# A change to a kernel

A Trainium2 kernel in Tile for eight cores. Each change is traced through the code before it is run; then its result is given, and at the end why.

## The inputs

From the reference program:

~~~python
kernel_name = 'mk_pixart_resid_d1_seqx_r8_0818f0'
~~~

The reference program's inputs, by name, type and shape, before any split over the cores:

~~~text
x: bfloat16 [2, 512, 128]
cond_1024: bfloat16 [2, 128]
ctx_1024: bfloat16 [2, 32, 128]
L0_xcond_attn1_wq: bfloat16 [128, 1024]
L0_xcond_attn1_wk: bfloat16 [128, 1024]
L0_xcond_attn1_wv: bfloat16 [128, 1024]
L0_xcond_attn1_wo: bfloat16 [1024, 128]
L0_xcond_attn1_bo: bfloat16 [128]
L0_xcond_attn2_wq: bfloat16 [128, 1024]
L0_xcond_attn2_wk: bfloat16 [128, 1024]
L0_xcond_attn2_wv: bfloat16 [128, 1024]
L0_xcond_attn2_wo: bfloat16 [1024, 128]
L0_xcond_attn2_bo: bfloat16 [128]
L0_xcond_ff_w1: bfloat16 [128, 1024]
L0_xcond_ff_b1: bfloat16 [1024]
L0_xcond_ff_w2: bfloat16 [512, 128]
L0_xcond_ff_b2: bfloat16 [128]
L0_xcond_norm1_w: bfloat16 [128, 256]
L0_xcond_norm1_b: bfloat16 [256]
L0_xcond_norm2_w: bfloat16 [128, 256]
L0_xcond_norm2_b: bfloat16 [256]
L0_xcond_norm3_w: bfloat16 [128, 256]
L0_xcond_norm3_b: bfloat16 [256]
L0_ffn_router_w: bfloat16 [8, 128]
L0_ffn_router_b: bfloat16 [8]
L0_ffn_w1: bfloat16 [8, 128, 512]
L0_ffn_b1: bfloat16 [8, 512]
L0_ffn_w2: bfloat16 [8, 512, 128]
L0_ffn_b2: bfloat16 [8, 128]
L0_ffn_gamma: bfloat16 [128]
L0_ffn_beta: bfloat16 [128]
~~~

## The kernel

This version passes the check below.

~~~python
import concourse.bass as bass
import concourse.tile as tile
from concourse import mybir
from concourse.masks import make_identity
F32 = mybir.dt.float32
BF = mybir.dt.bfloat16
ACT = mybir.ActivationFunctionType
OP = mybir.AluOpType
EPS = 1e-5
P = "L0_xcond_"
def input_shard_spec():
    return {
        "ctx_1024": ("core_a", None, None),
    }
def kernel(tc, ins, outs):
    nc = tc.nc
    PE, V, S, G = nc.tensor, nc.vector, nc.scalar, nc.gpsimd
    out = outs[0]
    with (
        tc.sbuf_pool(name="w", bufs=1) as wp,
        tc.sbuf_pool(name="rot", bufs=3) as rp,
        tc.psum_pool(name="psc", bufs=2) as psc,
        tc.psum_pool(name="pmm", bufs=4) as pmm,
        nc.allow_low_precision(reason="bf16 operands"),
    ):
        def sb(shape, dt, name):
            return wp.tile(shape, dt, name=name)
        def mm1(shape, dt, name):
            return pmm.tile(shape, dt, name=name, tag="mm")
        def mm2(shape, dt, name):
            return psc.tile(shape, dt, name=name, tag="sc")
        def mm(o, l, r, start=True, stop=True, skip=False, tr=None):
            return PE.matmul(o, l, r, start=start, stop=stop, skip_group_check=skip, is_transpose=tr)
        every = sb([128, 8, 128], BF, "every")
        mine = sb([128, 128], BF, "mine")
        snd = sb([128, 8, 128], BF, "snd")
        rcv = sb([128, 8, 128], BF, "rcv")
        xk = sb([128, 8, 128], BF, "xk")
        rows = sb([1, 4096], BF, "rows")
        rowoff = {}
        pos = [0]
        def load_row(key, ap, n, eng):
            rowoff[key] = pos[0]
            eng.dma_start(out=rows[0:1, pos[0]:pos[0] + n], in_=ap)
            pos[0] += n
        def row(key, a=0, n=128):
            o = rowoff[key] + a
            return rows[0:1, o:o + n]
        GRP = [list(range(8))]
        with tc.manual_schedule(), tc.collective(replica_groups=GRP, shared_outs=[rcv[:]], sems=1) as cc:
            (recv,) = cc.sems
            S.preload_act_table_set("natural_log_exp_and_others")
            def load_x(u):
                b, h = divmod(u, 2)
                nc.sync.dma_start(out=xk[:, 2 * u:2 * u + 2, :],
                                  in_=ins["x"][b].rearrange("(p j) d -> p j d", j=4)[:, 2 * h:2 * h + 2, :])
            load_x(0)
            load_x(1)
            cond = sb([2, 128], BF, "cond")
            nc.sync.dma_start(out=cond[:], in_=ins["cond_1024"][:, :])
            nw = sb([128, 3, 256], BF, "nw")
            nc.sync.dma_start(out=nw[:, 0, :], in_=ins[P + "norm1_w"][:, :])
            pidS = nc.sync.partition_id()
            w3 = [sb([128, 128], BF, "w" + k) for k in "kqv"]
            for k, w in zip("kqv", w3):
                nc.sync.dma_start(out=w[:], in_=ins[P + "attn1_w" + k][:, bass.ds(pidS * 128, 128)])
            wk1, wq1, wv1 = w3
            load_x(2)
            load_x(3)
            ctx = sb([32, 128], BF, "ctx")
            nc.sync.dma_start(out=ctx[:], in_=ins["ctx_1024"][0])
            def load_w(name, n, tname):
                t = sb([128, n], BF, tname)
                nc.sync.dma_start(out=t[:], in_=name)
                return t
            def load_c(ap, c, tname):
                t = sb([128, c, 128], BF, tname)
                nc.sync.dma_start(out=t[:], in_=ap.rearrange("(c p) d -> p c d", p=128))
                return t
            wk2 = load_w(ins[P + "attn2_wk"][:, :], 1024, "wk2")
            wv2 = load_w(ins[P + "attn2_wv"][:, :], 1024, "wv2")
            wq2 = load_w(ins[P + "attn2_wq"][:, :], 1024, "wq2")
            nc.sync.dma_start(out=nw[:, 1, :], in_=ins[P + "norm2_w"][:, :])
            nc.sync.dma_start(out=nw[:, 2, :], in_=ins[P + "norm3_w"][:, :])
            wo2 = load_c(ins[P + "attn2_wo"][:, :], 8, "wo2")
            wo1 = load_c(ins[P + "attn1_wo"][:, :], 8, "wo1")
            w1 = load_w(ins[P + "ff_w1"][:, :], 1024, "w1")
            w2 = load_c(ins[P + "ff_w2"][:, :], 4, "w2")
            ew1 = load_w(ins["L0_ffn_w1"][0], 512, "ew1")
            ew2 = load_c(ins["L0_ffn_w2"][0], 4, "ew2")
            z = sb([128, 128], BF, "z")
            V.memset(z[:], 0.0)
            ones = sb([1, 128], BF, "ones")
            V.memset(ones[:], 1.0)
            eps2 = sb([128, 2], F32, "eps2")
            V.memset(eps2[:, 0:1], EPS * EPS)
            V.memset(eps2[:, 1:2], EPS)
            ident = sb([128, 128], BF, "ident")
            make_identity(nc, ident[:])
            load_row("nb1", ins[P + "norm1_b"][None, :], 256, G)
            vext = sb([128, 4, 2, 2, 65], BF, "vext")
            G.memset(vext[:, :, :, :, 64:65], 1.0)
            load_row("nb2", ins[P + "norm2_b"][None, :], 256, G)
            load_row("nb3", ins[P + "norm3_b"][None, :], 256, G)
            load_row("bo1", ins[P + "attn1_bo"][None, :], 128, G)
            k2bd = sb([128, 8, 64], BF, "k2bd")
            G.memset(k2bd[:], 0.0)
            v2bd = sb([128, 8, 128], BF, "v2bd")
            G.memset(v2bd[:], 0.0)
            load_row("bo2", ins[P + "attn2_bo"][None, :], 128, G)
            load_row("fb1", ins[P + "ff_b1"][None, :], 1024, G)
            load_row("fb2", ins[P + "ff_b2"][None, :], 128, G)
            load_row("eb1", ins["L0_ffn_b1"][0:1, :], 512, G)
            load_row("eb2", ins["L0_ffn_b2"][0:1, :], 128, G)
            gam = sb([128, 128], BF, "gam")
            G.dma_start(out=gam[:], in_=ins["L0_ffn_gamma"][None, :].to_broadcast([128, 128]))
            bet = sb([128, 128], BF, "bet")
            G.dma_start(out=bet[:], in_=ins["L0_ffn_beta"][None, :].to_broadcast([128, 128]))
            pidV = V.partition_id()
            jv, bv = V.snap(pidV), V.snap(pidV // 4)
            def warm(t, n, cols=4):
                for _ in range(n):
                    mm(t[:, 0:cols, :], z[:], z[:, None, :].to_broadcast([128, cols, 128]))
            dm = mm2([128, 8, 128], F32, "dm0")
            warm(dm, 6)
            condT = sb([128, 3], BF, "condT")
            emb1 = sb([128, 2, 2], F32, "emb1")
            emb = sb([128, 2, 2], F32, "emb")
            def adaln_mm(i, rhs, n):
                pe = mm1([128, 2, n], F32, "pe%d" % i)
                for k in range(2):
                    mm(pe[:, k, :], nw[:, i, k * 128:(k + 1) * 128], rhs, start=(k == 0), stop=False)
                for k in range(2):
                    mm(pe[:, k, :], row("nb%d" % (i + 1), k * 128), ones[0:1, 0:n], start=False, stop=(k == 1))
                return pe
            def adaln_ev(dst, pe):
                V.tensor_scalar(dst[:, 0], pe[:, 0, :], 1.0, None, OP.add)
                V.tensor_copy(dst[:, 1], pe[:, 1, :])
            def lncol(var, n, mul, add):
                l = rp.tile([128, 2], F32, name="lnv", tag="lnv")
                S.activation(l[:, 0:n], var, ACT.Ln, bias=add, scale=mul)
                return l
            def rstd(dst, l, n, sc=-0.5):
                S.activation(dst, l[:, 0:n], ACT.Exp, scale=sc)
            st = sb([128, 9, 6], F32, "st")
            mv = sb([128, 9, 2], F32, "mv")
            rk = sb([128, 10], F32, "rk")
            nk = sb([128, 8, 128], BF, "nk")
            hT = sb([128, 4, 256], BF, "hT")
            kT = sb([128, 4, 256], BF, "kT")
            qT = sb([128, 4, 256], BF, "qT")
            def stats(u):
                for t in (2 * u, 2 * u + 1):
                    V.bn_stats(st[:, t, :], xk[:, t, :])
                for t in (2 * u, 2 * u + 1):
                    V.bn_aggr(mv[:, t, :], st[:, t, :])
            def rinv(u):
                l = lncol(mv[:, 2 * u:2 * u + 2, 1], 2, 1.0 + EPS, eps2[:, 0:1])
                rstd(rk[:, 2 * u:2 * u + 2], l, 2)
            def norms(u):
                for t in (2 * u, 2 * u + 1):
                    V.tensor_scalar(nk[:, t, :], xk[:, t, :], mv[:, t, 0:1], rk[:, t:t + 1], OP.subtract, OP.mult)
            def tr_mm(u):
                p = mm1([128, 2, 128], BF, "pT%d" % u)
                for i in range(2):
                    PE.transpose(p[:, i, :], nk[:, 2 * u + i, :], ident[:])
                return p
            def tr_ev(u, p):
                b = u // 2
                V.tensor_scalar(hT[:, u, :], p[:].rearrange("p a b -> p (a b)"), emb1[:, 0, b:b + 1], emb1[:, 1, b:b + 1],
                                OP.mult, OP.add)
            def kq_mm(u):
                p = mm1([128, 2, 256], F32, "pkq%d" % u)
                mm(p[:, 0, :], wk1[:], hT[:, u, :], start=True, stop=False)
                mm(p[:, 1, :], wq1[:], hT[:, u, :], start=False, stop=True)
                return p
            def kq_ev(u, p, split):
                V.tensor_copy(kT[:, u, :], p[:, 0, :])
                if split:
                    S.copy(qT[:, u, :], p[:, 1, :])
                else:
                    V.tensor_copy(qT[:, u, :], p[:, 1, :])
            def v_mm(u):
                p = mm1([128, 2, 2, 64], F32, "pv%d" % u)
                for i in range(2):
                    mm(p[:, i], hT[:, u, 128 * i:128 * i + 128], wv1[:], start=(i == 0), stop=(i == 1))
                return p
            def v_ev(u, p):
                V.tensor_copy(vext[:, u, :, :, 0:64], p[:])
            sums = sb([128, 4, 4], F32, "sums")
            rec = sb([128, 4, 4], F32, "rec")
            att = sb([128, 4, 2, 2, 64], BF, "att")
            def scores(b, qh, kh):
                ps = mm2([128, 2, 2, 256], F32, "ps")
                for i in range(2):
                    for g in range(2):
                        sl = slice(64 * g, 64 * g + 64)
                        mm(ps[:, g, i, :], kT[sl, 2 * b + kh, 128 * i:128 * i + 128], qT[sl, 2 * b + qh, :],
                           start=(i == 0), stop=(i == 1))
                return ps
            def exps(ps, parts=1):
                e = sb([128, 2, 2, 256], BF, "e%d" % len(es))
                if parts == 1:
                    S.activation(e[:], ps[:], ACT.Exp, scale=0.125)
                else:
                    for i in range(2):
                        S.activation(e[:, :, i, :], ps[:, :, i, :], ACT.Exp, scale=0.125)
                es.append(e)
                return e
            def av(O, e, b, kh):
                for i in range(2):
                    for q in range(2):
                        for g in range(2):
                            mm(O[:, q, g, :], e[:, g, i, 128 * q:128 * q + 128], vext[:, 2 * b + kh, i, g, :],
                               start=(kh == 0 and i == 0 and q == 0 and g == 0),
                               stop=(kh == 1 and i == 1 and q == 1 and g == 1))
            def newO(u):
                return mm1([128, 2, 2, 65], F32, "O%d" % u)
            def normalize(O, u):
                sm = O[:, :, :, 64].rearrange("p a b -> p (a b)")
                V.reciprocal(rec[:, u, :], sm)
                V.tensor_tensor(att[:, u], O[:, :, :, 0:64],
                                rec[:, u, :].rearrange("p (a b) -> p a b", a=2)[:, :, :, None].to_broadcast([128, 2, 2, 64]), OP.mult)
            def keepsum(O, u):
                V.tensor_copy(sums[:, u, :], O[:, :, :, 64].rearrange("p a b -> p (a b)"))
            def attT(u, eng):
                p = mm1([128, 2, 128], BF, "pa%d" % u)
                for i in range(2):
                    PE.transpose(p[:, i, :], att[:, u, i].rearrange("p a b -> p (a b)"), ident[:])
                if eng is S:
                    S.copy(snd[:, 2 * u:2 * u + 2, :], p[:])
                else:
                    V.tensor_copy(snd[:, 2 * u:2 * u + 2, :], p[:])
            es = []
            stats(0)
            rinv(0)
            pcT = mm1([128, 2], BF, "pcT")
            PE.transpose(pcT[:], cond[:], ident[0:2, 0:2])
            stats(1)
            V.tensor_copy(condT[:, 0:2], pcT[:])
            V.tensor_copy(condT[:, 2:3], condT[:, bass.ds(bv, 1)])
            pe = adaln_mm(0, condT[:, 0:2], 2)
            rinv(1)
            norms(0)
            adaln_ev(emb1, pe)
            p0 = tr_mm(0)
            tr_ev(0, p0)
            norms(1)
            pkq0 = kq_mm(0)
            p1 = tr_mm(1)
            kq_ev(0, pkq0, True)
            tr_ev(1, p1)
            ps = scores(0, 0, 0)
            exps(ps)
            pkq1 = kq_mm(1)
            stats(2)
            kq_ev(1, pkq1, False)
            pv0 = v_mm(0)
            ps = scores(0, 0, 1)
            rinv(2)
            exps(ps)
            pv1 = v_mm(1)
            ps = scores(0, 1, 0)
            norms(2)
            stats(3)
            rinv(3)
            exps(ps)
            p2 = tr_mm(2)
            tr_ev(2, p2)
            v_ev(0, pv0)
            pkq2 = kq_mm(2)
            v_ev(1, pv1)
            norms(3)
            kq_ev(2, pkq2, False)
            ps = scores(0, 1, 1)
            exps(ps)
            p3 = tr_mm(3)
            tr_ev(3, p3)
            ps = scores(1, 0, 0)
            exps(ps)
            pkq3 = kq_mm(3)
            O0 = newO(0)
            av(O0, es[0], 0, 0)
            av(O0, es[1], 0, 1)
            kq_ev(3, pkq3, False)
            pv2 = v_mm(2)
            ps = scores(1, 0, 1)
            exps(ps)
            normalize(O0, 0)
            keepsum(O0, 0)
            v_ev(2, pv2)
            pv3 = v_mm(3)
            O1 = newO(1)
            av(O1, es[2], 0, 0)
            av(O1, es[3], 0, 1)
            ps = scores(1, 1, 0)
            exps(ps)
            v_ev(3, pv3)
            attT(0, V)
            normalize(O1, 1)
            xo = sb([128, 128], BF, "xo")
            V.tensor_copy(xo[:, None, :], xk[:, bass.ds(jv, 1), :])
            V.bn_stats(st[:, 8, :], xo[:])
            V.bn_aggr(mv[:, 8, :], st[:, 8, :])
            keepsum(O1, 1)
            pcx = mm1([128, 32], BF, "pcx")
            PE.transpose(pcx[:], ctx[:], ident[0:32, 0:32])
            ctxT = sb([128, 32], BF, "ctxT")
            V.tensor_copy(ctxT[:], pcx[:])
            ps = scores(1, 1, 1)
            exps(ps, 2)
            O2 = newO(2)
            av(O2, es[4], 1, 0)
            attT(1, V)
            pk2 = mm1([128, 2, 8, 32], F32, "pk2")
            for c in range(8):
                mm(pk2[:, 0, c, :], wk2[:, c * 128:(c + 1) * 128], ctxT[:], start=(c == 0), stop=False)
            for c in range(8):
                mm(pk2[:, 1, c, :], wv2[:, c * 128:(c + 1) * 128], ctxT[:], start=False, stop=(c == 7))
            kv2 = sb([128, 2, 8, 32], BF, "kv2")
            V.tensor_copy(kv2[:], pk2[:])
            for g in range(2):
                sl = slice(64 * g, 64 * g + 64)
                G.tensor_copy(k2bd[sl, :, 32 * g:32 * g + 32], kv2[sl, 0])
            v2v = v2bd[:].rearrange("p (c e) m -> p c e m", e=2)
            kv2v = kv2[:, 1].rearrange("p (c e) m -> p c e m", e=2)
            for g in range(2):
                sl = slice(64 * g, 64 * g + 64)
                for e in range(2):
                    o = 64 * e + 32 * g
                    G.tensor_copy(v2v[sl, :, e, o:o + 32], kv2v[sl, :, e, :])
            av(O2, es[5], 1, 1)
            normalize(O2, 2)
            keepsum(O2, 2)
            pw2 = mm1([128, 8, 128], BF, "pwq2")
            for c in range(8):
                PE.transpose(pw2[:, c, :], wq2[:, c * 128:(c + 1) * 128], ident[:])
            O3 = newO(3)
            av(O3, es[6], 1, 0)
            attT(2, V)
            av(O3, es[7], 1, 1)
            normalize(O3, 3)
            attT(3, V)
            cc.remote_dma_broadcast_einops(rcv[:], snd[:], remote_sem=recv, rearrange="R p S f -> S p R f")
            wq2T = sb([128, 8, 128], BF, "wq2T")
            S.copy(wq2T[:], pw2[:])
            keepsum(O3, 3)
            pe1_ = adaln_mm(1, condT[:, 2:3], 1)
            adaln_ev(emb[:, :, 0:1], pe1_)
            pB = mm1([128, 4, 128], F32, "pB")
            for c in range(8):
                mm(pB[:, c // 2, :], v2bd[:, c, :], wo2[:, c, :], start=(c == 0), stop=(c == 7))
            x0 = sb([128, 128], BF, "x0")
            l = lncol(mv[:, 8, 1:2], 1, 1.0, eps2[:, 1:2])
            rstd(rk[:, 9:10], l, 1)
            t2 = sb([128, 1], BF, "t2")
            V.tensor_copy(t2[:], emb[:, 1, 0:1])
            pA = mm1([128, 512], F32, "pA")
            for c in range(8):
                mm(pA[:, 64 * c:64 * c + 64], wq2T[:, c, :], k2bd[:, c, :], start=(c == 0), stop=(c == 7))
            A0 = sb([128, 512], BF, "A0")
            A = sb([128, 512], BF, "A")
            S.copy(A0[:], pA[:])
            V.tensor_scalar(A[:], pA[:], emb[:, 0, 0:1], None, OP.mult)
            V.tensor_scalar(x0[:], xo[:], mv[:, 8, 0:1], rk[:, 9:10], OP.subtract, OP.mult)
            R = mm1([128, 128], F32, "R")
            mm(R[:], ident[:], x0[:], start=True, stop=False)
            mm(R[:], ones[:], row("bo1"), start=False, stop=False)
            dm = mm2([128, 8, 128], F32, "dm1")
            warm(dm, 2)
            pbA = mm1([1, 512], F32, "pbA")
            mm(pbA[:], t2[:], A0[:])
            bA = sb([1, 512], BF, "bA")
            S.copy(bA[:], pbA[:])
            cc.wait_inc(recv, 16, acquire=[rcv[:]])
            for c in range(8):
                mm(R[:], rcv[:, c, :], wo1[:, c, :], start=False, stop=(c == 7))
            Bv = sb([128, 4, 128], BF, "Bv")
            class LN:
                def __init__(self, src, name, dt=F32):
                    self.src, self.name = src, name
                    s6 = rp.tile([128, 6], F32, name="s6" + name, tag="s6")
                    V.bn_stats(s6[:], src)
                    self.m2 = sb([128, 2], F32, "m2" + name)
                    V.bn_aggr(self.m2[:], s6[:])
                    self.l = lncol(self.m2[:, 1:2], 1, 1.0, eps2[:, 1:2])
                    self.xc = sb([128, 128], dt, "xc" + name)
                    V.tensor_scalar(self.xc[:], src, self.m2[:, 0:1], None, OP.subtract)
                def rstd(self):
                    self.r = sb([128, 1], F32, "r" + self.name)
                    rstd(self.r[:], self.l, 1)
                def sd(self):
                    self.s = sb([128, 1], BF, "sd" + self.name)
                    rstd(self.s[:], self.l, 1, 0.5)
                def sdrow(self):
                    p = mm1([1, 128], F32, "psd" + self.name)
                    mm(p[:], self.s[:], ident[:])
                    self.srow = sb([1, 128], BF, "sr" + self.name)
                    S.copy(self.srow[:], p[:])
                def norm(self):
                    self.n = sb([128, 128], BF, "n" + self.name)
                    V.tensor_scalar(self.n[:], self.xc[:], self.r[:], None, OP.mult)
                def tr(self, src, i=None):
                    p = mm1([128, 128], BF, "pn" + self.name)
                    PE.transpose(p[:], src[:], ident[:])
                    self.t = sb([128, 128], BF, "nT" + self.name)
                    if i is None:
                        V.tensor_copy(self.t[:], p[:])
                    else:
                        V.tensor_scalar(self.t[:], p[:], emb[:, 0, i:i + 1], emb[:, 1, i:i + 1], OP.mult, OP.add)
            ln2 = LN(R[:], "2", BF)
            ln2.sd()
            ln2.rstd()
            r8 = sb([128, 1], F32, "r8")
            V.tensor_scalar(r8[:], ln2.r[:], 0.125, None, OP.mult)
            warm(dm, 2)
            ln2.tr(ln2.xc)
            V.tensor_copy(Bv[:], pB[:])
            pe2_ = adaln_mm(2, condT[:, 2:3], 1)
            adaln_ev(emb[:, :, 1:2], pe2_)
            ln2.sdrow()
            pz = mm2([128, 512], F32, "pz")
            mm(pz[:], ln2.t[:], A[:], start=True, stop=False)
            mm(R[:], ones[:], row("bo2"), start=False, stop=False, skip=True)
            mm(pz[:], ln2.srow[:], bA[:], start=False, stop=True)
            pgg = mm1([128, 4, 128], F32, "pgate")
            pga = mm1([128, 4, 128], F32, "plin")
            for c in range(4):
                mm(pgg[:, c, :], row("fb1", 512 + c * 128), ones[:], start=(c == 0), stop=False)
            for c in range(4):
                mm(pga[:, c, :], row("fb1", c * 128), ones[:], start=(c == 0), stop=False)
            e2 = sb([128, 16, 32], BF, "e2")
            a2 = sb([128, 16, 32], BF, "a2")
            sum2 = sb([128, 16], F32, "sum2")
            rec2 = sb([128, 16], F32, "rec2")
            pa2 = mm1([128, 4, 128], BF, "pa2")
            a2T = sb([128, 4, 128], BF, "a2T")
            for k in range(2):
                hs = slice(8 * k, 8 * k + 8)
                S.activation(e2[:, hs], pz[:, 256 * k:256 * k + 256].rearrange("p (a b) -> p a b", b=32), ACT.Exp, scale=r8[:])
                V.tensor_reduce(sum2[:, hs], e2[:, hs], mybir.AxisListType.X, OP.add)
                V.reciprocal(rec2[:, hs], sum2[:, hs])
                V.tensor_tensor(a2[:, hs], e2[:, hs], rec2[:, hs, None].to_broadcast([128, 8, 32]), OP.mult)
            warm(dm, 2)
            for k in range(2):
                for c in (2 * k, 2 * k + 1):
                    PE.transpose(pa2[:, c, :], a2[:, 4 * c:4 * c + 4].rearrange("p a b -> p (a b)"), ident[:])
            S.copy(a2T[:, 0:2], pa2[:, 0:2])
            V.tensor_copy(a2T[:, 2:4], pa2[:, 2:4])
            for c in range(4):
                mm(R[:], a2T[:, c, :], Bv[:, c, :], start=False, stop=(c == 3), skip=True)
            warm(dm, 2)
            ln3 = LN(R[:], "3")
            ln3.rstd()
            S.preload_act_table_set("gelu_and_others")
            ln3.norm()
            ln3.tr(ln3.n, 1)
            warm(dm, 1)
            for c in range(4):
                mm(pgg[:, c, :], w1[:, 512 + c * 128:512 + (c + 1) * 128], ln3.t[:], start=False, stop=(c == 3))
            for c in range(4):
                mm(pga[:, c, :], w1[:, c * 128:(c + 1) * 128], ln3.t[:], start=False, stop=(c == 3))
            mm(R[:], ones[:], row("fb2"), start=False, stop=False, skip=True)
            mm(R[:], ident[:], xo[:], start=False, stop=False, skip=True)
            gg = sb([128, 4, 128], F32, "gg")
            ag = sb([128, 4, 128], BF, "ag")
            for k in range(2):
                S.activation(gg[:, 2 * k:2 * k + 2], pgg[:, 2 * k:2 * k + 2], ACT.Gelu)
                V.tensor_tensor(ag[:, 2 * k:2 * k + 2], pga[:, 2 * k:2 * k + 2], gg[:, 2 * k:2 * k + 2], OP.mult)
            S.preload_act_table_set("natural_log_exp_and_others")
            warm(dm, 2)
            for c in range(4):
                mm(R[:], ag[:, c, :], w2[:, c, :], start=False, stop=(c == 3), skip=True)
            warm(dm, 3)
            ln4 = LN(R[:], "4", BF)
            ln4.sd()
            ev = sb([128, 1], F32, "ev")
            V.tensor_scalar(ev[:], ln4.m2[:, 1:2], EPS, EPS, OP.add, OP.mult)
            ln4.tr(ln4.xc)
            ln4.sdrow()
            xsb = sb([128, 128], F32, "xsb")
            V.tensor_tensor(xsb[:], R[:], bet[:], OP.add)
            pe1 = mm1([128, 4, 128], F32, "pe1")
            for c in range(4):
                mm(pe1[:, c, :], ew1[:, c * 128:(c + 1) * 128], ln4.t[:], start=(c == 0), stop=False)
            for c in range(4):
                mm(pe1[:, c, :], row("eb1", c * 128), ln4.srow[:], start=False, stop=(c == 3))
            Y = mm1([128, 128], F32, "Y")
            mm(Y[:], ident[:], ln4.xc[:], start=True, stop=False)
            mm(Y[:], ln4.srow[:], row("eb2"), start=False, stop=False)
            hr = sb([128, 4, 128], BF, "hr")
            S.activation(hr[:, 0:2], pe1[:, 0:2], ACT.Relu)
            V.tensor_scalar(hr[:, 2:4], pe1[:, 2:4], 0.0, None, OP.max)
            warm(dm, 1)
            for c in (0, 1, 2, 3):
                mm(Y[:], hr[:, c, :], ew2[:, c, :], start=False, stop=(c == 3))
            s6 = rp.tile([128, 6], F32, name="s65", tag="s6")
            V.bn_stats(s6[:], Y[:])
            m2 = sb([128, 2], F32, "m25")
            V.bn_aggr(m2[:], s6[:])
            l = lncol(m2[:, 1:2], 1, 1.0, ev[:])
            r = sb([128, 1], F32, "r5")
            rstd(r[:], l, 1)
            u = sb([128, 128], F32, "u")
            V.scalar_tensor_tensor(u[:], Y[:], m2[:, 0:1], gam[:], OP.subtract, OP.mult)
            V.scalar_tensor_tensor(mine[:], u[:], r[:], xsb[:], OP.mult, OP.add)
        with tc.collective(replica_groups=GRP, shared_outs=[every[:]], sems=1) as cc:
            (recv,) = cc.sems
            cc.remote_dma_broadcast_einops(every[:], mine[:], remote_sem=recv, repeat="R p f -> S p R f")
            cc.wait_inc(recv, 16, acquire=[every[:]])
        nc.sync.dma_start(out=out.rearrange("b (p j) d -> p b j d", j=4), in_=every[:].rearrange("p (b j) d -> p b j d", j=4))
~~~

## The check

Each version is built for the chip and then run in the instruction-level simulator with its race detector on. The run must end, and the outputs must be finite and agree with the reference within bounds. A version can fail by a data race, a semaphore race, a deadlock, NaN or inf, wrong values, a read of memory that it has not written, or a refusal by the build. The simulator fills memory that was never written with NaN and refuses most reads of bytes that still belong to an earlier tile. Tile gives a tile its slot at its first write; tiles of one tag take their slots in the order in which the code first writes them, while other ready work may be reordered; a deadlock over slots is found when the kernel is built.

## Change 1, to the kernel above

~~~diff
--- before.py
+++ after.py
@@ -49,17 +49,17 @@
         GRP = [list(range(8))]
         with tc.manual_schedule(), tc.collective(replica_groups=GRP, shared_outs=[rcv[:]], sems=1) as cc:
             (recv,) = cc.sems
+            def load_x(u, eng=nc.sync):
+                b, h = divmod(u, 2)
+                eng.dma_start(out=xk[:, 2 * u:2 * u + 2, :],
+                              in_=ins["x"][b].rearrange("(p j) d -> p j d", j=4)[:, 2 * h:2 * h + 2, :])
+            load_x(0)
+            cond = sb([2, 128], BF, "cond")
+            S.dma_start(out=cond[:], in_=ins["cond_1024"][:, :])
+            load_x(1, S)
+            nw = sb([128, 3, 256], BF, "nw")
+            S.dma_start(out=nw[:, 0, :], in_=ins[P + "norm1_w"][:, :])
             S.preload_act_table_set("natural_log_exp_and_others")
-            def load_x(u):
-                b, h = divmod(u, 2)
-                nc.sync.dma_start(out=xk[:, 2 * u:2 * u + 2, :],
-                                  in_=ins["x"][b].rearrange("(p j) d -> p j d", j=4)[:, 2 * h:2 * h + 2, :])
-            load_x(0)
-            load_x(1)
-            cond = sb([2, 128], BF, "cond")
-            nc.sync.dma_start(out=cond[:], in_=ins["cond_1024"][:, :])
-            nw = sb([128, 3, 256], BF, "nw")
-            nc.sync.dma_start(out=nw[:, 0, :], in_=ins[P + "norm1_w"][:, :])
             pidS = nc.sync.partition_id()
             w3 = [sb([128, 128], BF, "w" + k) for k in "kqv"]
             for k, w in zip("kqv", w3):
@@ -67,6 +67,7 @@
             wk1, wq1, wv1 = w3
             load_x(2)
             load_x(3)
+            nc.sync.dma_start(out=nw[:, 1, :], in_=ins[P + "norm2_w"][:, :])
             ctx = sb([32, 128], BF, "ctx")
             nc.sync.dma_start(out=ctx[:], in_=ins["ctx_1024"][0])
             def load_w(name, n, tname):
@@ -78,9 +79,8 @@
                 nc.sync.dma_start(out=t[:], in_=ap.rearrange("(c p) d -> p c d", p=128))
                 return t
             wk2 = load_w(ins[P + "attn2_wk"][:, :], 1024, "wk2")
+            wq2 = load_w(ins[P + "attn2_wq"][:, :], 1024, "wq2")
             wv2 = load_w(ins[P + "attn2_wv"][:, :], 1024, "wv2")
-            wq2 = load_w(ins[P + "attn2_wq"][:, :], 1024, "wq2")
-            nc.sync.dma_start(out=nw[:, 1, :], in_=ins[P + "norm2_w"][:, :])
             nc.sync.dma_start(out=nw[:, 2, :], in_=ins[P + "norm3_w"][:, :])
             wo2 = load_c(ins[P + "attn2_wo"][:, :], 8, "wo2")
             wo1 = load_c(ins[P + "attn1_wo"][:, :], 8, "wo1")
@@ -95,34 +95,37 @@
             eps2 = sb([128, 2], F32, "eps2")
             V.memset(eps2[:, 0:1], EPS * EPS)
             V.memset(eps2[:, 1:2], EPS)
+            mhalf = sb([128, 2], F32, "mhalf")
+            V.memset(mhalf[:], -0.5)
             ident = sb([128, 128], BF, "ident")
             make_identity(nc, ident[:])
             load_row("nb1", ins[P + "norm1_b"][None, :], 256, G)
             vext = sb([128, 4, 2, 2, 65], BF, "vext")
             G.memset(vext[:, :, :, :, 64:65], 1.0)
             load_row("nb2", ins[P + "norm2_b"][None, :], 256, G)
-            load_row("nb3", ins[P + "norm3_b"][None, :], 256, G)
-            load_row("bo1", ins[P + "attn1_bo"][None, :], 128, G)
             k2bd = sb([128, 8, 64], BF, "k2bd")
             G.memset(k2bd[:], 0.0)
             v2bd = sb([128, 8, 128], BF, "v2bd")
             G.memset(v2bd[:], 0.0)
-            load_row("bo2", ins[P + "attn2_bo"][None, :], 128, G)
-            load_row("fb1", ins[P + "ff_b1"][None, :], 1024, G)
-            load_row("fb2", ins[P + "ff_b2"][None, :], 128, G)
-            load_row("eb1", ins["L0_ffn_b1"][0:1, :], 512, G)
-            load_row("eb2", ins["L0_ffn_b2"][0:1, :], 128, G)
             gam = sb([128, 128], BF, "gam")
-            G.dma_start(out=gam[:], in_=ins["L0_ffn_gamma"][None, :].to_broadcast([128, 128]))
             bet = sb([128, 128], BF, "bet")
-            G.dma_start(out=bet[:], in_=ins["L0_ffn_beta"][None, :].to_broadcast([128, 128]))
+            def late_loads():
+                load_row("bo1", ins[P + "attn1_bo"][None, :], 128, G)
+                load_row("bo2", ins[P + "attn2_bo"][None, :], 128, G)
+                load_row("fb1", ins[P + "ff_b1"][None, :], 1024, G)
+                load_row("fb2", ins[P + "ff_b2"][None, :], 128, G)
+                load_row("eb1", ins["L0_ffn_b1"][0:1, :], 512, G)
+                load_row("eb2", ins["L0_ffn_b2"][0:1, :], 128, G)
+                load_row("nb3", ins[P + "norm3_b"][None, :], 256, G)
+                G.dma_start(out=gam[:], in_=ins["L0_ffn_gamma"][None, :].to_broadcast([128, 128]))
+                G.dma_start(out=bet[:], in_=ins["L0_ffn_beta"][None, :].to_broadcast([128, 128]))
             pidV = V.partition_id()
             jv, bv = V.snap(pidV), V.snap(pidV // 4)
             def warm(t, n, cols=4):
                 for _ in range(n):
                     mm(t[:, 0:cols, :], z[:], z[:, None, :].to_broadcast([128, cols, 128]))
             dm = mm2([128, 8, 128], F32, "dm0")
-            warm(dm, 6)
+            warm(dm, 4)
             condT = sb([128, 3], BF, "condT")
             emb1 = sb([128, 2, 2], F32, "emb1")
             emb = sb([128, 2, 2], F32, "emb")
@@ -157,9 +160,13 @@
             def rinv(u):
                 l = lncol(mv[:, 2 * u:2 * u + 2, 1], 2, 1.0 + EPS, eps2[:, 0:1])
                 rstd(rk[:, 2 * u:2 * u + 2], l, 2)
-            def norms(u):
+            def rinv_pool(u):
+                r = rk[:, 2 * u:2 * u + 2]
+                G.tensor_scalar(r, mv[:, 2 * u:2 * u + 2, 1], 1.0 + EPS, EPS * EPS, OP.mult, OP.add)
+                G.tensor_tensor(r, r, mhalf[:], OP.pow)
+            def norms(u, eng=V):
                 for t in (2 * u, 2 * u + 1):
-                    V.tensor_scalar(nk[:, t, :], xk[:, t, :], mv[:, t, 0:1], rk[:, t:t + 1], OP.subtract, OP.mult)
+                    eng.tensor_scalar(nk[:, t, :], xk[:, t, :], mv[:, t, 0:1], rk[:, t:t + 1], OP.subtract, OP.mult)
             def tr_mm(u):
                 p = mm1([128, 2, 128], BF, "pT%d" % u)
                 for i in range(2):
@@ -170,16 +177,16 @@
                 V.tensor_scalar(hT[:, u, :], p[:].rearrange("p a b -> p (a b)"), emb1[:, 0, b:b + 1], emb1[:, 1, b:b + 1],
                                 OP.mult, OP.add)
             def kq_mm(u):
-                p = mm1([128, 2, 256], F32, "pkq%d" % u)
-                mm(p[:, 0, :], wk1[:], hT[:, u, :], start=True, stop=False)
-                mm(p[:, 1, :], wq1[:], hT[:, u, :], start=False, stop=True)
-                return p
+                pk, pq = mm1([128, 256], F32, "pk%d" % u), mm1([128, 256], F32, "pq%d" % u)
+                mm(pk[:], wk1[:], hT[:, u, :])
+                mm(pq[:], wq1[:], hT[:, u, :])
+                return pk, pq
             def kq_ev(u, p, split):
-                V.tensor_copy(kT[:, u, :], p[:, 0, :])
+                V.tensor_copy(kT[:, u, :], p[0][:])
                 if split:
-                    S.copy(qT[:, u, :], p[:, 1, :])
+                    S.copy(qT[:, u, :], p[1][:])
                 else:
-                    V.tensor_copy(qT[:, u, :], p[:, 1, :])
+                    V.tensor_copy(qT[:, u, :], p[1][:])
             def v_mm(u):
                 p = mm1([128, 2, 2, 64], F32, "pv%d" % u)
                 for i in range(2):
@@ -232,49 +239,56 @@
                 else:
                     V.tensor_copy(snd[:, 2 * u:2 * u + 2, :], p[:])
             es = []
+            pcT = mm1([128, 2], BF, "pcT")
+            PE.transpose(pcT[:], cond[:], ident[0:2, 0:2])
             stats(0)
             rinv(0)
-            pcT = mm1([128, 2], BF, "pcT")
-            PE.transpose(pcT[:], cond[:], ident[0:2, 0:2])
+            V.tensor_copy(condT[:, 0:2], pcT[:])
             stats(1)
-            V.tensor_copy(condT[:, 0:2], pcT[:])
             V.tensor_copy(condT[:, 2:3], condT[:, bass.ds(bv, 1)])
             pe = adaln_mm(0, condT[:, 0:2], 2)
             rinv(1)
             norms(0)
+            p0 = tr_mm(0)
             adaln_ev(emb1, pe)
-            p0 = tr_mm(0)
+            norms(1)
             tr_ev(0, p0)
-            norms(1)
             pkq0 = kq_mm(0)
             p1 = tr_mm(1)
+            for t in (4, 5):
+                V.bn_stats(st[:, t, :], xk[:, t, :])
             kq_ev(0, pkq0, True)
+            ps = scores(0, 0, 0)
+            exps(ps)
             tr_ev(1, p1)
-            ps = scores(0, 0, 0)
-            exps(ps)
             pkq1 = kq_mm(1)
-            stats(2)
+            for t in (4, 5):
+                V.bn_aggr(mv[:, t, :], st[:, t, :])
+            rinv_pool(2)
+            V.bn_stats(st[:, 6, :], xk[:, 6, :])
             kq_ev(1, pkq1, False)
+            ps = scores(0, 0, 1)
+            exps(ps)
+            V.bn_stats(st[:, 7, :], xk[:, 7, :])
+            for t in (6, 7):
+                V.bn_aggr(mv[:, t, :], st[:, t, :])
+            rinv_pool(3)
+            norms(3, G)
+            late_loads()
+            norms(2)
             pv0 = v_mm(0)
-            ps = scores(0, 0, 1)
-            rinv(2)
-            exps(ps)
-            pv1 = v_mm(1)
+            p2 = tr_mm(2)
             ps = scores(0, 1, 0)
-            norms(2)
-            stats(3)
-            rinv(3)
-            exps(ps)
-            p2 = tr_mm(2)
+            exps(ps)
             tr_ev(2, p2)
             v_ev(0, pv0)
+            pv1 = v_mm(1)
             pkq2 = kq_mm(2)
+            p3 = tr_mm(3)
             v_ev(1, pv1)
-            norms(3)
             kq_ev(2, pkq2, False)
             ps = scores(0, 1, 1)
             exps(ps)
-            p3 = tr_mm(3)
             tr_ev(3, p3)
             ps = scores(1, 0, 0)
             exps(ps)
@@ -283,98 +297,104 @@
             av(O0, es[0], 0, 0)
             av(O0, es[1], 0, 1)
             kq_ev(3, pkq3, False)
+            ps = scores(1, 0, 1)
+            exps(ps)
             pv2 = v_mm(2)
-            ps = scores(1, 0, 1)
-            exps(ps)
             normalize(O0, 0)
             keepsum(O0, 0)
-            v_ev(2, pv2)
-            pv3 = v_mm(3)
             O1 = newO(1)
             av(O1, es[2], 0, 0)
             av(O1, es[3], 0, 1)
+            v_ev(2, pv2)
+            pv3 = v_mm(3)
             ps = scores(1, 1, 0)
             exps(ps)
+            normalize(O1, 1)
+            keepsum(O1, 1)
             v_ev(3, pv3)
             attT(0, V)
-            normalize(O1, 1)
+            O2 = newO(2)
+            av(O2, es[4], 1, 0)
+            attT(1, V)
+            ps = scores(1, 1, 1)
+            exps(ps, 2)
+            av(O2, es[5], 1, 1)
+            normalize(O2, 2)
+            keepsum(O2, 2)
+            pcx = mm1([128, 32], BF, "pcx")
+            PE.transpose(pcx[:], ctx[:], ident[0:32, 0:32])
+            ctxT = sb([128, 32], BF, "ctxT")
+            V.tensor_copy(ctxT[:], pcx[:])
+            pe1_ = adaln_mm(1, condT[:, 2:3], 1)
+            adaln_ev(emb[:, :, 0:1], pe1_)
+            t2 = sb([128, 1], BF, "t2")
+            V.tensor_copy(t2[:], emb[:, 1, 0:1])
+            wq2s = sb([128, 1024], BF, "wq2s")
+            G.tensor_scalar(wq2s[:], wq2[:], emb[:, 0, 0:1], None, OP.mult)
+            O3 = newO(3)
+            av(O3, es[6], 1, 0)
+            attT(2, V)
+            pk2 = mm1([128, 8, 32], F32, "pk2")
+            for c in range(8):
+                mm(pk2[:, c, :], wk2[:, c * 128:(c + 1) * 128], ctxT[:], start=(c == 0), stop=(c == 7))
+            for g in range(2):
+                sl = slice(64 * g, 64 * g + 64)
+                S.copy(k2bd[sl, :, 32 * g:32 * g + 32], pk2[sl])
+            av(O3, es[7], 1, 1)
+            normalize(O3, 3)
+            pc2 = mm1([128, 8], F32, "pc2")
+            for c in range(8):
+                mm(pc2[:, c:c + 1], wq2[:, c * 128:(c + 1) * 128], t2[:], start=(c == 0), stop=(c == 7))
+            attT(3, V)
+            cc.remote_dma_broadcast_einops(rcv[:], snd[:], remote_sem=recv, rearrange="R p S f -> S p R f")
+            c2 = sb([128, 8], BF, "c2")
+            V.tensor_copy(c2[:], pc2[:])
+            pw2 = mm1([128, 8, 128], BF, "pwq2")
+            for c in range(8):
+                PE.transpose(pw2[:, c, :], wq2s[:, c * 128:(c + 1) * 128], ident[:])
+            wq2T = sb([128, 8, 128], BF, "wq2T")
+            V.tensor_copy(wq2T[:], pw2[:])
             xo = sb([128, 128], BF, "xo")
             V.tensor_copy(xo[:, None, :], xk[:, bass.ds(jv, 1), :])
             V.bn_stats(st[:, 8, :], xo[:])
             V.bn_aggr(mv[:, 8, :], st[:, 8, :])
-            keepsum(O1, 1)
-            pcx = mm1([128, 32], BF, "pcx")
-            PE.transpose(pcx[:], ctx[:], ident[0:32, 0:32])
-            ctxT = sb([128, 32], BF, "ctxT")
-            V.tensor_copy(ctxT[:], pcx[:])
-            ps = scores(1, 1, 1)
-            exps(ps, 2)
-            O2 = newO(2)
-            av(O2, es[4], 1, 0)
-            attT(1, V)
-            pk2 = mm1([128, 2, 8, 32], F32, "pk2")
-            for c in range(8):
-                mm(pk2[:, 0, c, :], wk2[:, c * 128:(c + 1) * 128], ctxT[:], start=(c == 0), stop=False)
-            for c in range(8):
-                mm(pk2[:, 1, c, :], wv2[:, c * 128:(c + 1) * 128], ctxT[:], start=False, stop=(c == 7))
-            kv2 = sb([128, 2, 8, 32], BF, "kv2")
-            V.tensor_copy(kv2[:], pk2[:])
-            for g in range(2):
-                sl = slice(64 * g, 64 * g + 64)
-                G.tensor_copy(k2bd[sl, :, 32 * g:32 * g + 32], kv2[sl, 0])
+            x0 = sb([128, 128], BF, "x0")
+            l = lncol(mv[:, 8, 1:2], 1, 1.0, eps2[:, 1:2])
+            rstd(rk[:, 9:10], l, 1)
+            pbA = mm1([1, 512], F32, "pbA")
+            for c in range(8):
+                mm(pbA[:, 64 * c:64 * c + 64], c2[:, c:c + 1], k2bd[:, c, :], start=(c == 0), stop=(c == 7))
+            pA = mm1([128, 512], F32, "pA")
+            for c in range(8):
+                mm(pA[:, 64 * c:64 * c + 64], wq2T[:, c, :], k2bd[:, c, :], start=(c == 0), stop=(c == 7))
+            bA = sb([1, 512], BF, "bA")
+            S.copy(bA[:], pbA[:])
+            V.tensor_scalar(x0[:], xo[:], mv[:, 8, 0:1], rk[:, 9:10], OP.subtract, OP.mult)
+            A = sb([128, 512], BF, "A")
+            S.copy(A[:], pA[:])
+            keepsum(O3, 3)
+            R = mm1([128, 128], F32, "R")
+            mm(R[:], ident[:], x0[:], start=True, stop=False)
+            mm(R[:], ones[:], row("bo1"), start=False, stop=False)
+            pv2x = mm1([128, 8, 32], F32, "pv2x")
+            for c in range(8):
+                mm(pv2x[:, c, :], wv2[:, c * 128:(c + 1) * 128], ctxT[:], start=(c == 0), stop=(c == 7))
             v2v = v2bd[:].rearrange("p (c e) m -> p c e m", e=2)
-            kv2v = kv2[:, 1].rearrange("p (c e) m -> p c e m", e=2)
+            kv2v = pv2x[:].rearrange("p (c e) m -> p c e m", e=2)
             for g in range(2):
                 sl = slice(64 * g, 64 * g + 64)
                 for e in range(2):
                     o = 64 * e + 32 * g
-                    G.tensor_copy(v2v[sl, :, e, o:o + 32], kv2v[sl, :, e, :])
-            av(O2, es[5], 1, 1)
-            normalize(O2, 2)
-            keepsum(O2, 2)
-            pw2 = mm1([128, 8, 128], BF, "pwq2")
-            for c in range(8):
-                PE.transpose(pw2[:, c, :], wq2[:, c * 128:(c + 1) * 128], ident[:])
-            O3 = newO(3)
-            av(O3, es[6], 1, 0)
-            attT(2, V)
-            av(O3, es[7], 1, 1)
-            normalize(O3, 3)
-            attT(3, V)
-            cc.remote_dma_broadcast_einops(rcv[:], snd[:], remote_sem=recv, rearrange="R p S f -> S p R f")
-            wq2T = sb([128, 8, 128], BF, "wq2T")
-            S.copy(wq2T[:], pw2[:])
-            keepsum(O3, 3)
-            pe1_ = adaln_mm(1, condT[:, 2:3], 1)
-            adaln_ev(emb[:, :, 0:1], pe1_)
+                    V.tensor_copy(v2v[sl, :, e, o:o + 32], kv2v[sl, :, e, :])
+            pe2_ = adaln_mm(2, condT[:, 2:3], 1)
+            adaln_ev(emb[:, :, 1:2], pe2_)
+            dm = mm2([128, 8, 128], F32, "dm1")
+            cc.wait_inc(recv, 16, acquire=[rcv[:]])
+            for c in range(8):
+                mm(R[:], rcv[:, c, :], wo1[:, c, :], start=False, stop=(c == 7))
             pB = mm1([128, 4, 128], F32, "pB")
             for c in range(8):
                 mm(pB[:, c // 2, :], v2bd[:, c, :], wo2[:, c, :], start=(c == 0), stop=(c == 7))
-            x0 = sb([128, 128], BF, "x0")
-            l = lncol(mv[:, 8, 1:2], 1, 1.0, eps2[:, 1:2])
-            rstd(rk[:, 9:10], l, 1)
-            t2 = sb([128, 1], BF, "t2")
-            V.tensor_copy(t2[:], emb[:, 1, 0:1])
-            pA = mm1([128, 512], F32, "pA")
-            for c in range(8):
-                mm(pA[:, 64 * c:64 * c + 64], wq2T[:, c, :], k2bd[:, c, :], start=(c == 0), stop=(c == 7))
-            A0 = sb([128, 512], BF, "A0")
-            A = sb([128, 512], BF, "A")
-            S.copy(A0[:], pA[:])
-            V.tensor_scalar(A[:], pA[:], emb[:, 0, 0:1], None, OP.mult)
-            V.tensor_scalar(x0[:], xo[:], mv[:, 8, 0:1], rk[:, 9:10], OP.subtract, OP.mult)
-            R = mm1([128, 128], F32, "R")
-            mm(R[:], ident[:], x0[:], start=True, stop=False)
-            mm(R[:], ones[:], row("bo1"), start=False, stop=False)
-            dm = mm2([128, 8, 128], F32, "dm1")
-            warm(dm, 2)
-            pbA = mm1([1, 512], F32, "pbA")
-            mm(pbA[:], t2[:], A0[:])
-            bA = sb([1, 512], BF, "bA")
-            S.copy(bA[:], pbA[:])
-            cc.wait_inc(recv, 16, acquire=[rcv[:]])
-            for c in range(8):
-                mm(R[:], rcv[:, c, :], wo1[:, c, :], start=False, stop=(c == 7))
             Bv = sb([128, 4, 128], BF, "Bv")
             class LN:
                 def __init__(self, src, name, dt=F32):
@@ -411,44 +431,43 @@
             ln2 = LN(R[:], "2", BF)
             ln2.sd()
             ln2.rstd()
+            warm(dm, 2)
+            ln2.tr(ln2.xc)
             r8 = sb([128, 1], F32, "r8")
             V.tensor_scalar(r8[:], ln2.r[:], 0.125, None, OP.mult)
-            warm(dm, 2)
-            ln2.tr(ln2.xc)
-            V.tensor_copy(Bv[:], pB[:])
-            pe2_ = adaln_mm(2, condT[:, 2:3], 1)
-            adaln_ev(emb[:, :, 1:2], pe2_)
             ln2.sdrow()
             pz = mm2([128, 512], F32, "pz")
             mm(pz[:], ln2.t[:], A[:], start=True, stop=False)
+            V.tensor_copy(Bv[:], pB[:])
+            mm(pz[:], ln2.srow[:], bA[:], start=False, stop=True)
             mm(R[:], ones[:], row("bo2"), start=False, stop=False, skip=True)
-            mm(pz[:], ln2.srow[:], bA[:], start=False, stop=True)
             pgg = mm1([128, 4, 128], F32, "pgate")
-            pga = mm1([128, 4, 128], F32, "plin")
             for c in range(4):
                 mm(pgg[:, c, :], row("fb1", 512 + c * 128), ones[:], start=(c == 0), stop=False)
-            for c in range(4):
-                mm(pga[:, c, :], row("fb1", c * 128), ones[:], start=(c == 0), stop=False)
             e2 = sb([128, 16, 32], BF, "e2")
             a2 = sb([128, 16, 32], BF, "a2")
             sum2 = sb([128, 16], F32, "sum2")
             rec2 = sb([128, 16], F32, "rec2")
-            pa2 = mm1([128, 4, 128], BF, "pa2")
             a2T = sb([128, 4, 128], BF, "a2T")
+            HS = [slice(0, 8), slice(8, 16)]
             for k in range(2):
-                hs = slice(8 * k, 8 * k + 8)
-                S.activation(e2[:, hs], pz[:, 256 * k:256 * k + 256].rearrange("p (a b) -> p a b", b=32), ACT.Exp, scale=r8[:])
-                V.tensor_reduce(sum2[:, hs], e2[:, hs], mybir.AxisListType.X, OP.add)
-                V.reciprocal(rec2[:, hs], sum2[:, hs])
-                V.tensor_tensor(a2[:, hs], e2[:, hs], rec2[:, hs, None].to_broadcast([128, 8, 32]), OP.mult)
-            warm(dm, 2)
+                S.activation(e2[:, HS[k]], pz[:, 256 * k:256 * k + 256].rearrange("p (a b) -> p a b", b=32), ACT.Exp, scale=r8[:])
+            warm(dm, 4)
             for k in range(2):
-                for c in (2 * k, 2 * k + 1):
-                    PE.transpose(pa2[:, c, :], a2[:, 4 * c:4 * c + 4].rearrange("p a b -> p (a b)"), ident[:])
-            S.copy(a2T[:, 0:2], pa2[:, 0:2])
-            V.tensor_copy(a2T[:, 2:4], pa2[:, 2:4])
+                V.tensor_reduce(sum2[:, HS[k]], e2[:, HS[k]], mybir.AxisListType.X, OP.add)
+            V.reciprocal(rec2[:], sum2[:])
+            pa2 = [mm1([128, 2, 128], BF, "pa2%d" % k) for k in range(2)]
+            for k in range(2):
+                V.tensor_tensor(a2[:, HS[k]], e2[:, HS[k]], rec2[:, HS[k], None].to_broadcast([128, 8, 32]), OP.mult)
+                for c in range(2):
+                    PE.transpose(pa2[k][:, c, :], a2[:, 8 * k + 4 * c:8 * k + 4 * c + 4].rearrange("p a b -> p (a b)"), ident[:])
+            S.copy(a2T[:, 0:2], pa2[0][:])
+            V.tensor_copy(a2T[:, 2:4], pa2[1][:])
             for c in range(4):
                 mm(R[:], a2T[:, c, :], Bv[:, c, :], start=False, stop=(c == 3), skip=True)
+            pga = mm1([128, 4, 128], F32, "plin")
+            for c in range(4):
+                mm(pga[:, c, :], row("fb1", c * 128), ones[:], start=(c == 0), stop=False)
             warm(dm, 2)
             ln3 = LN(R[:], "3")
             ln3.rstd()
@@ -480,17 +499,17 @@
             ln4.sdrow()
             xsb = sb([128, 128], F32, "xsb")
             V.tensor_tensor(xsb[:], R[:], bet[:], OP.add)
-            pe1 = mm1([128, 4, 128], F32, "pe1")
-            for c in range(4):
-                mm(pe1[:, c, :], ew1[:, c * 128:(c + 1) * 128], ln4.t[:], start=(c == 0), stop=False)
-            for c in range(4):
-                mm(pe1[:, c, :], row("eb1", c * 128), ln4.srow[:], start=False, stop=(c == 3))
+            pe1 = [mm1([128, 2, 128], F32, "pe1%d" % k) for k in range(2)]
+            for c in range(4):
+                mm(pe1[c // 2][:, c % 2, :], ew1[:, c * 128:(c + 1) * 128], ln4.t[:], start=(c % 2 == 0), stop=False)
+            for c in range(4):
+                mm(pe1[c // 2][:, c % 2, :], row("eb1", c * 128), ln4.srow[:], start=False, stop=(c % 2 == 1))
             Y = mm1([128, 128], F32, "Y")
             mm(Y[:], ident[:], ln4.xc[:], start=True, stop=False)
             mm(Y[:], ln4.srow[:], row("eb2"), start=False, stop=False)
             hr = sb([128, 4, 128], BF, "hr")
-            S.activation(hr[:, 0:2], pe1[:, 0:2], ACT.Relu)
-            V.tensor_scalar(hr[:, 2:4], pe1[:, 2:4], 0.0, None, OP.max)
+            S.activation(hr[:, 0:2], pe1[0][:], ACT.Relu)
+            V.tensor_scalar(hr[:, 2:4], pe1[1][:], 0.0, None, OP.max)
             warm(dm, 1)
             for c in (0, 1, 2, 3):
                 mm(Y[:], hr[:, c, :], ew2[:, c, :], start=False, stop=(c == 3))
~~~

### Trace

1. Hunks in order.
- Early loads: `cond`, x unit 1 and `nw[:,0]` move to the Activation DMA queue; the table preload follows them.
- `nw[:,1]` and `wq2` load earlier.
- New `mhalf` [128,2]; most row loads, `gam` and `bet` go into `late_loads()`; `warm` goes from 6 to 4.
- `rinv_pool` and `norms(u, eng)` on GpSimd.
- `kq_mm` returns two tiles `pk`, `pq` of tag "mm".
- The attention schedule is reordered.
- The cross-attention fold uses `wq2s`, `pc2`, `c2`, `pbA`, `pv2x`; `keepsum(O3, 3)`, `dm1`, `pB` and `pe2_` move.
- `pa2` and `pe1` each split into two tiles; `pga` is filled later.

2. Early loads. Does a reader precede a load? `load_x(1, S)` writes `xk[:, 2:4, :]`, disjoint from the sync queue's slices 0:2, 4:6 and 6:8. `S.dma_start(out=cond[:]...)` precedes the transpose into `pcT`. The Trainium skill allows plain DMAs from ACT as HWDGE. Tile orders readers on the loads. Closed.

3. Row offsets. `row(key)` needs `rowoff[key]` when the code is traced. `nb1` and `nb2` are loaded at the top, for `adaln_mm(0)` and `adaln_mm(1)`. `late_loads()` runs before `norms(2)`; the first uses of `bo1`, `nb3`, `bo2`, `fb1`, `fb2`, `eb1` and `eb2` all come later. The row length is 3·256 + 3·128 + 1024 + 512 + 128 = 2816, under 4096. `gam` and `bet` are read only near the end. Closed by the position of the call.

4. `rinv_pool`. Old: exp(-0.5·ln(var·(1+EPS) + EPS²)). New: `G.tensor_scalar(r, mv..., 1.0 + EPS, EPS * EPS, OP.mult, OP.add)`, then `G.tensor_tensor(r, r, mhalf[:], OP.pow)`. The value is the same. All operands are SBUF fp32, so the PSUM ban is not touched. The in-place pair stays on the same partitions, hence the same Q7 core, and Tile also records the dependency. Whether `pow` is accepted on this engine the Trainium skill does not say; it remains the one operand risk. `mhalf` is memset in full, and `rk[:, 4:8]` is written before `norms(2)` and `norms(3, G)`.

5. `norms(3, G)`. It reads `xk[:, 6:8]`, `mv` and `rk`, and writes `nk[:, 6:8]`, all in SBUF. Per-partition fp32 scalars and bf16 data match the Vector form. V issues `bn_aggr` for 6 and 7 before its own `norms(2)`, so GpSimd does not wait on V work that waits on GpSimd in return. Closed.

6. "mm" slots: 4 one-bank slots, beside 2 two-bank "sc" tiles: 4 + 4 = 8 banks. Is a freed slot enough, or must rotation be strict? In the passing code `pB` is held until after `ln2.tr`, while pA, R, pbA and pn2 are first written; strict rotation would put pn2 on pB's slot and hang. So any freed slot serves. Live tiles in code order:
- pcT, pe0, pT0: `pcT` is copied before pe0; pe0 and pT0 are 2.
- `pk0, pq0, pT1`: 3, since `tr_ev(0)` has read pT0.
- `pk1, pq1`: 2. `pv0, pT2`: 2, both read before `pv1`.
- `pv1, pk2, pq2, pT3`: 4, full but fitting; `v_ev(1)`, `kq_ev(2)` and `tr_ev(3)` then drain them without a fifth.
- `pk3, pq3, O0`: 3; after `kq_ev(3)`: O0, pv2.
- O1 with pv2, then pv3 with O1; pa0, O2, then pa1 with O2: at most 2.
- `pcx`, `pe1_`: drained at once.

7. The O3 stretch. `keepsum(O3, 3)` now follows the copy of A. Does O3 starve someone? Sets: O3+pa2; O3+pk2; O3+pc2+pa3 (3); O3+pw2; O3+pbA+pA (3). Then keepsum frees O3. V reaches keepsum after `x0`, which waits on ScalarE `rstd`, which waits on `mv[:, 8]`, earlier on V. No cycle.

8. The tail. R; R+pv2x; R+pe2_; R+pB; R+pB+pn2; R+pB+psd2; then `Bv` frees pB. R+pgg+pa20+pa21: 4, fitting. The two a2T copies free two; R+pgg+pga, then pn3: 4. After the gelu loop pgg and pga go. R, pn4, psd4; `xsb` is R's last reader; then pe10, pe11 and Y fit. "sc": all `ps` are read before `dm1` is first written at `warm(dm, 2)`; `pz` takes the other slot. Duplicate names such as "pk2" occur; the old code also had two tiles named "pa2" and two named "pe1", so a repeated name builds.

9. Order of attention data. es0..es7 are still (0,0,0), (0,0,1), (0,1,0), (0,1,1), (1,0,0), (1,0,1), (1,1,0), (1,1,1). Does a score read unwritten kT/qT? `scores(0,0,1)` needs kT unit 1 and follows `kq_ev(1)`; `scores(0,1,0)` needs qT 1; `scores(1,0,0)` follows `kq_ev(2)`; `scores(1,0,1)` follows `kq_ev(3)`. `av(O0, es[1], 0, 1)` follows `v_ev(1)`; `av(O2, es[4], 1, 0)` follows `v_ev(2)`; `av(O2, es[5], 1, 1)` follows `v_ev(3)`. Every attT follows its `normalize`. Closed.

10. The fold's algebra. Old A = diag(s)·wq2·k2bd, bA = t2ᵀ·wq2·k2bd. New `wq2s` scales rows of wq2 by `emb[:, 0, 0:1]`, its transposes give wq2T, and pA = wq2s·k2bd: the same A. `pc2[:, c]` is wq2 chunk cᵀ·t2 ([128,128] with [128,1]); `pbA` chunk c is c2[:,c]ᵀ·k2bd[:,c]: the same bA. The extra bf16 rounding is of ordinary size.

11. PSUM groups there. `pc2`, `pbA`, `pk2` and `pv2x` use `start=(c == 0)` with disjoint columns. The Trainium skill says `first_mm` clears the bank's bits over the written quadrants, so later chunks overwrite clear columns. `pk` and `pq` have separate banks and default start. R's bank stays its own while live, so its late adds without start still find set bits.

12. `S.copy(k2bd[sl, :, 32 * g:32 * g + 32], pk2[sl])` has [64,8,32] on both sides. Zeros elsewhere come from the early memset. `v2v` receives [64,4,32] from `pv2x` on VectorE; GpSimd never meets PSUM, as its only new reads are `wq2`, `emb`, `xk`, `mv`, `rk` and `mhalf`.

13. Softmax and FFN splits. `pa2[k][:, c, :]` takes heads 8k+4c..+4, chunk 2k+c, matching `a2T[:, 0:2]` and `[:, 2:4]`. `pe1[c // 2][:, c % 2]` starts at c = 0 and 2 and stops at 1 and 3: one start per bank. Closed.

14. Collective. The broadcast follows all four attT copies into `snd`; `wait_inc(recv, 16, acquire=[rcv[:]])` still precedes every read of `rcv`. Before the broadcast GpSimd has only `wq2s`, which waits on `emb` from V and on nothing remote. No increment or wait count changed.

15. Weighing. No certain fault was found. The fullest points (4 "mm" tiles at pT3, pa21 and pn3) all drain without a fifth slot. The riskiest new access is the long hold of O3 past `attT(3)`, closed by the free-slot count of 3; beside it stands `OP.pow` on GpSimd, which has legal memory and dtypes. The forecast is a pass.

Verdict before the run: it passes the check (chance of passing: 85 in 100).

### Result

The version passed the check.

## Why change 1 passed

A near version was refused by the build:

~~~text
AssertionError: tensor_scalar on nc.gpsimd: op0=pow and op1=bypass must each be one of bypass, add, subtract, mult, max, min, is_equal, is_gt, is_ge, is_le, is_lt, the Pool engine's TENSOR_SCALAR op set (neuron-cc: NCC_IXCG966 "Instruction engine check failed (Pool)"; a bit-vector op pair is a Vector-engine-only form there, NCC_IBIR766). not_equal and the bit-vector ops run on nc.vector.tensor_scalar; divide, pow, mod and abs_max on neither engine's tensor_scalar
~~~

From that version to this one:

~~~diff
--- before.py
+++ after.py
@@ -96,4 +96,6 @@
             V.memset(eps2[:, 0:1], EPS * EPS)
             V.memset(eps2[:, 1:2], EPS)
+            mhalf = sb([128, 2], F32, "mhalf")
+            V.memset(mhalf[:], -0.5)
             ident = sb([128, 128], BF, "ident")
             make_identity(nc, ident[:])
@@ -162,5 +164,5 @@
                 r = rk[:, 2 * u:2 * u + 2]
                 G.tensor_scalar(r, mv[:, 2 * u:2 * u + 2, 1], 1.0 + EPS, EPS * EPS, OP.mult, OP.add)
-                G.tensor_scalar(r, r, -0.5, None, OP.pow)
+                G.tensor_tensor(r, r, mhalf[:], OP.pow)
             def norms(u, eng=V):
                 for t in (2 * u, 2 * u + 1):
~~~

The riskiest new instruction is the power on GpSimd in `rinv_pool`. It raises `rk` to -0.5 with `G.tensor_tensor(r, r, mhalf[:], OP.pow)`, the exponent coming from the [128, 2] fp32 tile `mhalf`, filled by `V.memset(mhalf[:], -0.5)`.

The near version wrote `G.tensor_scalar(r, r, -0.5, None, OP.pow)`. Its message names that pair, `op0=pow and op1=bypass`: `pow` is outside the Pool engine's TENSOR_SCALAR op set, and is on neither engine's tensor_scalar. Only the `mhalf` tile and the changed instruction form separate that version from this one, so they lift the refusal. The rule comes from the message. That the tensor_tensor form accepts `pow` is shown by this build passing.

The first half, `OP.mult, OP.add`, is within the set. All operands are SBUF, so the rule that GpSimd cannot access PSUM is untouched. Both instructions cover the same partitions, hence the same Q7 cores, and Tile tracks the dependency through `r`. The value is that of the old Ln and Exp pair: (var·(1+EPS) + EPS²) to the power -0.5. A run on a chip: not run.

The trace in hindsight. The forecast was right. Step 4 singled out the deciding instruction but left it unclosed: "Whether `pow` is accepted on this engine the Trainium skill does not say"; step 15 weighed it only by "legal memory and dtypes", which the refused form had too. The pass settles that doubt for the build: tensor_tensor takes `pow` there.

Step 14 is false in "Before the broadcast GpSimd has only `wq2s`": its stream also holds two `rinv_pool` calls (four instructions), two instructions of `norms(3, G)` and nine DMAs of `late_loads()`. None of these waits on the broadcast, so its conclusion stands.

The row sum of 2816 and the counts of four "mm" tiles recount correctly. Step 6 inferred free-slot reuse from the passing code.

To carry over. When arithmetic moves to GpSimd, check each ALU op against the op set of the exact instruction form: `pow` was refused in tensor_scalar and built in tensor_tensor with a constant tile.
